# A change to a kernel

A Trainium2 kernel in raw Bass. Each change is traced through the code before it is run; then its result is given, and at the end why.

## The inputs

From the reference program:

~~~python
kernel_name = 'mk_gps_d1_gnn_r8_7e26f8'
~~~

The reference program's inputs, by name, type and shape:

~~~text
x: float32 [6250, 256]
src: int32 [206250]
dst: int32 [206250]
L0_gnn_W: float32 [256, 256]
L0_gnn_attn_l: float32 [1, 8, 32]
L0_gnn_attn_r: float32 [1, 8, 32]
L0_gnn_bias: float32 [256]
L0_mix_W_qkv: float32 [256, 768]
L0_mix_b_qkv: float32 [768]
L0_mix_W_out: float32 [256, 256]
L0_mix_b_out: float32 [256]
L0_ffn_Wr: float32 [256, 8]
L0_ffn_br: float32 [8]
L0_ffn_W1: float32 [8, 256, 512]
L0_ffn_b1: float32 [8, 512]
L0_ffn_W2: float32 [8, 512, 256]
L0_ffn_b2: float32 [8, 256]
L0_ffn_gamma: float32 [256]
L0_ffn_beta: float32 [256]
~~~

## The kernel

This version passes the check below. Parts that the changes do not touch are left out, as marked.

~~~python
import math
from contextlib import ExitStack
import concourse.bass as bass
from concourse import mybir
F32 = mybir.dt.float32
BF16 = mybir.dt.bfloat16
I32 = mybir.dt.int32
ALU = mybir.AluOpType
ACT = mybir.ActivationFunctionType
AX = mybir.AxisListType
RMAX = bass.bass_isa.ReduceOp.max
P = 128
N = 6250
C = 256
H = 8
HC = C // H
KC = C // P
NT = -(-N // P)
LAST = N - (NT - 1) * P
E = 206250
G = 2
EG = G * P
U = -(-E // EG)
STEPS = U + NT - 1
SB = 4
LAG = 2
TB = SB * G
NB = -(-STEPS // SB)
A1 = 8
Q_MID = 2
R3 = 3
IT = NB // R3
KCH = -(-(NB * SB + SB) // P)
KS = KCH * P
UCH = -(-U // P)
NONE = 16384
TW = C + H
PARTS = 3
AW = 2 * H
NE = 8
F = 512
FC = F // P
TOP = 2
CAPACITY = float(math.ceil(N * 1.25 / NE))
SLOPE = 0.2
LN_EPS = 1e-5
EPS_DIV = 1e-7
EPS_NORM = 1e-12
TINY = 1e-30
SPREAD = 40.0
BIG = 1e30
XP = 7
NXP = NT // XP
XH = 4 * XP
XD = NT - 10
FG = 3
HB = [2, 3, 7, 2, 3, 7, 2, 3]
HB_BEFORE = [-1, 0, -2] + [f - 2 for f in range(3, len(HB))]
NG = NT // FG
A2_LAST = NT - 1
KV = A2_LAST + 1
B_FIRST = KV + 1
B_LAST = B_FIRST + (NT - 1) // R3
assert NB == IT * R3 + 1 and NT == FG * NG + 1 and (NT - 1) % R3 == 0 and (NT - 1) % A1 == 0 and B_LAST < IT
assert NT == 3 * A1 * Q_MID + 1
def wait(eng, sem, count):
    if isinstance(count, int) and count <= 0:
        return
    eng.wait_ge(sem, count)
class Chain:
    def __init__(self, eng, sem, base=0):
        self.eng, self.sem, self.n = eng, sem, base
    def __call__(self, ins):
        ins.then_inc(self.sem, 1)
        self.n = self.n + 1
        self.eng.wait_ge(self.sem, self.n)
def build(nc, x, src, dst, W, attn_l, attn_r, gnn_bias, W_qkv, b_qkv, W_out, b_out,
          Wr, br, W1, b1, W2, b2, gamma, beta, out):
    h_tab = nc.dram_tensor("h_tab", [NT * P, TW], F32).ap()
    xx_d = nc.dram_tensor("xx_d", [NT, P, 2 * C], F32).ap()
    xn_d, xnt_d = xx_d[:, :, 0:C], xx_d[:, :, C:2 * C]
    q2t_d = nc.dram_tensor("q2t_d", [NT, P, C], F32).ap()
    with ExitStack() as ctx:
        def sb(name, shape, dt=F32):
            return ctx.enter_context(nc.sbuf_tensor(name, shape, dt))
        def sem(name):
            return ctx.enter_context(nc.semaphore(name))
        def sems(name, n):
            return [sem(f"{name}{i}") for i in range(n)]
        bank = [ctx.enter_context(nc.psum_tensor(f"bank{i}", [P, 512], F32)) for i in range(8)]
        X = sb("X", [P, NT, C])
        acc = sb("acc", [P, NT * TW])
        WORK = R3 * TB * (TW + P + P // 2)
        work = sb("work", [P, WORK])
        a2c = sb("a2c", [P, NT * AW])
        a2p = sb("a2p", [P, NT * PARTS * AW], BF16)
        a1t = sb("a1t", [P, NT, H])
        cols = sb("cols", [P, 2 * KS * G])
        srcT = cols[:, 0:KS * G].bitcast(I32)
        dstT = cols[:, KS * G:2 * KS * G]
        t_acc = sb("t_acc", [1, KS], I32)
        t_a2c = sb("t_a2c", [1, KS], I32)
        idx = sb("idx", [P, R3, TB], I32)
        zb = sb("zb", [P, R3, 3, TB * H])
        ident = sb("ident", [P, P])
        iota_p = sb("iota_p", [P, P])
        ones = sb("ones", [P, P])
        wg = sb("wg", [P, KC, C + 2 * H])
        wqkv = sb("wqkv", [P, KC, 3 * C])
        kx = sb("kx", [P, KC, C + 2])
        wout = kx[:, :, 0:C]
# ... lines 112 to 143 left out
        RW = TB * TW
        ring = [work[:, q * RW:(q + 1) * RW].rearrange("p (j w) -> p j w", w=TW) for q in range(R3)]
        s0 = R3 * RW
        hot = [work[:, s0 + q * TB * P:s0 + (q + 1) * TB * P].rearrange("p (j d) -> p j d", d=P)
               for q in range(R3)]
        s1 = s0 + R3 * TB * P
        hotT = [work[:, s1 + q * TB * P // 2:s1 + (q + 1) * TB * P // 2].bitcast(BF16).rearrange("p (j d) -> p j d", d=P)
                for q in range(R3)]
# ... lines 152 to 159 left out
        o = 0
        def view(n):
            nonlocal o
            o += n
            return work[:, o - n:o]
# ... lines 165 to 171 left out
        ucol = view(KCH)
# ... lines 173 to 175 left out
        ucol_i = view(KCH).bitcast(I32)
        iotai = cmp.bitcast(I32)
        urow = view(2 * KS).rearrange("p (a n) -> p a n", a=2)
        f_src = view(KCH * EG).rearrange("p (c e) -> p c e", e=EG)
        f_dst = view(KCH * EG).rearrange("p (c e) -> p c e", e=EG)
        g_src, g_dst = (f.bitcast(I32) for f in (f_src, f_dst))
        assert o <= WORK, (o, WORK)
        A_COLS = A1 * (2 * C + C + 2 * H)
        o = 0
        def early(n):
            nonlocal o
            o += n
            return acc[:, o - n:o]
# ... lines 189 to 207 left out
        def acc_tile(t):
            return acc[:, t * TW:(t + 1) * TW]
# ... lines 210 to 226 left out
        f_ready = sem("f_ready")
# ... lines 228 to 235 left out
        wvo_made = sem("wvo_made")
# ... lines 237 to 250 left out
        c_ready = sem("c_ready")
# ... lines 252 to 255 left out
        seg_spread = sem("seg_spread")
        seg_own = sem("seg_own")
        idx_ready = sem("idx_ready")
        step_begun = sem("step_begun")
        gathered = sems("gathered", R3)
        hot_ready = sem("hot_ready")
        hot_turned = sem("hot_turned")
        hotT_kept = sem("hotT_kept")
        a2c_picked = sem("a2c_picked")
        z_own = sem("z_own")
        u_ready = sem("u_ready")
        ex_ready = sem("ex_ready")
        den_ready = sem("den_ready")
        msg_ready = sem("msg_ready")
# ... lines 270 to 321 left out
        XC = (NT - 1) // 6
        NX1, NX = 2 * TOP, 2 * TOP + 2
        NWG, NW = 3, 9
        TT = 3
        TA = A1 * Q_MID
        def phases(eng, batch):
            def three(i, side, first=False):
                for q in range(R3):
                    batch(i, q, side, first)
            three(0, "qk")
            with eng.Fori(1, A2_LAST) as i:
                three(i, "qk")
            three(A2_LAST, "qk")
            three(KV, "kv")
            three(B_FIRST, "mix", True)
            with eng.Fori(B_FIRST + 1, B_LAST) as i:
                three(i, "mix")
            three(B_LAST, "mix_end")
            with eng.Fori(B_LAST + 1, IT) as i:
                three(i, "")
            batch(IT, 0, "", False)
        def first_pass(eng, tile):
            for p in range(A1):
                tile(p, p, 0)
            for p in range(A1):
                tile((Q_MID - 1) * A1 + p, p, Q_MID - 1)
            yield
            with eng.Fori(Q_MID, NT // A1) as i:
                for p in range(A1):
                    tile(i * A1 + p, p, i)
            tile(NT - 1, 0, NT // A1)
        def table_chunks(t):
            n = t - (TA - TT) if isinstance(t, int) else -1
            return range(KCH * n // TT, KCH * (n + 1) // TT) if 0 <= n < TT else ()
        def all_stored(eng, sems_):
            for p in range(A1):
                eng.wait_ge(sems_[p], 16 * ((NT - 1 - p) // A1 + 1))
        @block.sync
        def _(sp):
            sp.wait_ge(lastd_clear, 1)
            for c in range(UCH):
                n = min(P, U - c * P)
                sp.dma_start(lastd[0:n, c:c + 1], dst[c * P:c * P + n, EG - 1:EG],
                             allow_slow_non_contiguous=True).then_inc(lastd_loaded, 16)
            for c in range(6):
                sp.dma_start(X[:, c * XC:(c + 1) * XC, :], xv[:, c * XC:(c + 1) * XC, :]).then_inc(x_loaded[c], 16)
            sp.wait_ge(dve_own, 1)
            sp.dma_start(X[0:LAST, NT - 1, :], x[(NT - 1) * P:N, :]).then_inc(x_loaded[6], 16)
            def tile(t, p, n):
                sp.wait_ge(xnt_kept, t + 1)
                sp.dma_start(xx_d[bass.ds(t, 1)].rearrange("o p c -> p (o c)"), xx_a[p]).then_inc(xx_stored[p], 16)
                sp.wait_ge(h_kept, t + 1)
                sp.dma_start(h_tab[bass.ds(t * P, P), :], h_a[p][:, 0:TW]).then_inc(h_stored[p], 16)
            for _ in first_pass(sp, tile):
                pass
            all_stored(sp, xx_stored)
            def store_q2t(t):
                sp.wait_ge(q2t_kept, t + 1)
                sp.dma_start(q2t_d[bass.ds(t, 1)].rearrange("o p c -> p (o c)"),
                             q2t_c[:].rearrange("p k n -> p (k n)")).then_inc(q2t_stored, 16)
            def batch(i, q, side, first):
                if side == "qk" and q == 0:
                    wait(sp, qk_made, i)
                    sp.dma_start(xnt_c[:].rearrange("p k n -> p (k n)"),
                                 xnt_d[bass.ds(i, 1)].rearrange("o p c -> p (o c)")).then_inc(xnt_loaded, 16)
                    wait(sp, kx_added, i)
                    sp.sem_inc(load_begun, 1)
                    sp.dma_start(xn_c[:, 0:C], xn_d[bass.ds(i, 1)].rearrange("o p c -> p (o c)")).then_inc(xn_loaded, 16)
                    if not (isinstance(i, int) and i == 0):
                        store_q2t(i - 1)
                if side == "kv" and q == 0:
                    store_q2t(NT - 1)
                if side == "mix" or (side == "mix_end" and q == 0):
                    t = (i - B_FIRST) * R3 + q
                    if first and q == 0:
                        sp.wait_ge(q2t_stored, 16 * NT)
                        sp.wait_ge(q2_turned, NT)
                    wait(sp, mix_made, t - R3 + 1)
                    sp.dma_start(mix_in[q][0], xnt_d[bass.ds(t, 1)].rearrange("o p c -> p (o c)")).then_inc(mix_loaded[q], 16)
                    sp.dma_start(mix_in[q][1], q2t_d[bass.ds(t, 1)].rearrange("o p c -> p (o c)")).then_inc(mix_loaded[q], 16)
            phases(sp, batch)
            sp.wait_ge(x2_ready, 1)
            sp.dma_start(gb[:, 0, :], gamma.unsqueeze(0).to_broadcast([P, C])).then_inc(e_loaded, 16)
            sp.dma_start(gb[:, 1, :], beta.unsqueeze(0).to_broadcast([P, C])).then_inc(e_loaded, 16)
            sp.wait_ge(route_ready, 1)
            which = [sp.value_load(route_i[0:1, e:e + 1], min_val=0, max_val=NE - 1) for e in range(TOP)]
            for e, n in enumerate(which):
                sp.dma_start(w1_sb[:, e], W1[bass.ds(n, 1)].rearrange("o (k p) f -> p (o k) f", p=P)).then_inc(w1_loaded, 16)
                sp.dma_start(b1_sb[:, e, :], b1[bass.ds(n, 1)].rearrange("o (f p) -> p (o f)", p=P),
                             allow_slow_non_contiguous=True).then_inc(w1_loaded, 16)
            for e, n in enumerate(which):
                sp.dma_start(b2r[:, e, :], b2[bass.ds(n, 1)]).then_inc(e_loaded, 16)
                sp.dma_start(w2_sb[:, e], W2[bass.ds(n, 1)].rearrange("o (f p) d -> p (o f) d", p=P)).then_inc(e_loaded, 16)
            def store(g, p):
                sp.wait_ge(y_ready, g + 1)
                if isinstance(g, int) and g == NG:
                    sp.dma_start(out[g * FG * P:N, :], y[p][0:LAST, 0, :]).then_inc(out_stored[p], 16)
                    return
                sp.dma_start(out[bass.ds(g * FG * P, FG * P), :].rearrange("(t p) c -> p t c", p=P),
                             y[p][:, :, :]).then_inc(out_stored[p], 16)
# ... lines 422 to 428 left out
        def _(pool):
            nc.gpsimd.memset(ident[:], 0.0).then_inc(id_set, 1)
            nc.gpsimd.memset(ones[:], 1.0).then_inc(id_set, 1)
            pool.wait_ge(id_set, 1)
            nc.gpsimd.affine_select(out=ident[:], in_=ident[:], compare_op=ALU.not_equal, fill=1.0, base=0,
                                    pattern=[[-1, P]], channel_multiplier=1).then_inc(id_set, 1)
            nc.gpsimd.iota(iotai, pattern=[[1, KS]], base=0, channel_multiplier=0).then_inc(iota_set, 1)
            nc.gpsimd.iota(kcol.bitcast(I32), pattern=[[P, KCH]], base=0, channel_multiplier=1).then_inc(iota_set, 1)
            nc.gpsimd.iota(uio.bitcast(I32), pattern=[[P, UCH]], base=0, channel_multiplier=1).then_inc(iota_set, 1)
            nc.gpsimd.memset(acc[:, A_COLS:], 0.0).then_inc(acc_zero, 1)
            pool.wait_ge(ucol_ready, 1)
            for c in range(KCH):
                for g, table in ((g_src, src), (g_dst, dst)):
                    nc.gpsimd.indirect_dma_start(
                        out=g[:, c, :], out_offset=None, in_=table,
                        in_offset=bass.IndirectOffsetOnAxis(ap=ucol_i[:, c:c + 1], axis=0)).then_inc(steps_gathered, 16)
            pl = nc.gpsimd
            link = Chain(pool, pool_own)
            w4 = wqkv[:, :, 0:2 * C].rearrange("p k (a n) -> p k a n", a=2)
            pool.wait_ge(w_summed, 2)
            link(pl.tensor_scalar(small[:, 8:12], small[:, 0:4], -1.0 / C, None, ALU.mult))
            link(pl.tensor_scalar(small[0:1, 12:14], small[0:1, 4:6], -1.0 / C, None, ALU.mult))
# ... lines 451 to 455 left out
            link(pl.memset(xn_c[:, C:C + 1], 1.0))
            pool.sem_inc(wqk_ready, 1)
            pool.wait_ge(ext_ready, 1)
            nc.gpsimd.partition_all_reduce(amax[:, 1, :], amax[:, 0, :], P, RMAX).then_inc(ext_all, 1)
            for stored in (h_stored, xx_stored):
                all_stored(pool, stored)
            def batch(i, q, side, first):
                b = i * R3 + q
                pool.wait_ge(idx_ready, b + 1)
                for j in range(TB):
                    if j % G == 0:
                        wait(pool, summed, SB * (b - R3) + j // G + 1)
                        pool.sem_inc(step_begun, 1)
                    nc.gpsimd.indirect_dma_start(
                        out=ring[q][:, j, :], out_offset=None, in_=h_tab,
                        in_offset=bass.IndirectOffsetOnAxis(ap=idx[:, q, j:j + 1], axis=0)).then_inc(gathered[q], 16)
                if isinstance(i, int) and i == 0 and q == R3 - 1:
                    pool.wait_ge(flag_ready, 1)
                    wide = pool.value_load(flag[0:1, 0:1], min_val=0, max_val=1)
                    with pool.If(wide > 0):
                        seg_gathers()
            def seg_gathers():
                with pool.Fori(0, NB * TB) as j:
                    pool.wait_ge(seg_hot, j + 1)
                    nc.gpsimd.tensor_copy(seg_i[:], srcT[:, bass.ds(j, 1)]).then_inc(seg_idx, 1)
                    pool.wait_ge(seg_idx, j + 1)
                    pool.sem_inc(seg_begun, 1)
                    nc.gpsimd.indirect_dma_start(
                        out=seg_rows, out_offset=None, in_=h_tab,
                        in_offset=bass.IndirectOffsetOnAxis(ap=seg_i[:, 0:1], axis=0)).then_inc(seg_in, 16)
                pool.wait_ge(seg_hot, NB * TB + 1)
            phases(pool, batch)
            def stage(g, p, n):
                wait(pool, x2_turned, g - 1)
                a3 = acc[:].rearrange("p (t w) -> p t w", w=TW)
                nc.gpsimd.tensor_copy(x2s[p][:, 0:n, :], a3[:, bass.ds(g * FG, n), 0:C]).then_inc(x2_staged, 1)
            pool.wait_ge(x2_ready, XD)
            pool.wait_ge(x2_late, NT - XD)
            stage(0, 0, FG)
            stage(1, 1, FG)
# ... lines 496 to 500 left out
        def _(act):
# ... lines 502 to 516 left out
            def root(n, r):
                act.wait_ge(var_ready, n + 1)
                nc.scalar.activation(r, r, ACT.Sqrt).then_inc(root_ready, 1)
            root(0, rstd[:, 0:TA])
            def turned_xn(t, p, n):
                act.wait_ge(xn_turned, t + 1)
                wait(act, h_made, t - A1 + 1)
                wait(act, xx_stored[p], n * 16)
                nc.scalar.copy(xnt_a[p].rearrange("p k n -> p (k n)"), bank[p % 2][:, 0:C]).then_inc(xnt_kept, 1)
            def tile(t, p, n):
                if not (isinstance(t, int) and t in (TA - 1, NT - 1)):
                    turned_xn(t + 1, (p + 1) % A1, n + (p + 1) // A1)
                act.wait_ge(h_made, t + 1)
                wait(act, h_stored[p], n * 16)
                wait(act, a_kept, t - A1 + 1)
                nc.scalar.copy(h_a[p], bank[2 + p % 2][:, 0:C + 2 * H]).then_inc(h_kept, 1)
                for c in table_chunks(t):
                    act.wait_ge(steps_turned, c + 1)
# ... lines 535 to 540 left out
            for _ in first_pass(act, tile):
                root(1, rstd[:, TA:NT])
                turned_xn(TA, 0, Q_MID)
            act.wait_ge(steps_kept, 2 * KCH)
            def index(b, q):
                nc.scalar.copy(idx[:, q, :], srcT[:, bass.ds(b * TB, TB)]).then_inc(idx_ready, 1)
            def turned(b, q):
                wait(act, a2c_picked, b - R3 + 1)
                for k in range(2):
                    act.wait_ge(hot_turned, b * 2 + k + 1)
                    nc.scalar.copy(hotT[q][:, k * 4:k * 4 + 4, :].rearrange("p j d -> p (j d)"),
                                   bank[0][:]).then_inc(hotT_kept, 1)
            def weights(b, q):
                act.wait_ge(u_ready, b + 1)
                u = zb[:, q, 0, :].rearrange("p (j h) -> p j h", h=H)
                nc.scalar.activation(pk_ex, u, ACT.Exp).then_inc(ex_ready, 1)
                nc.scalar.activation(ring[q][:, :, C:TW], u, ACT.Exp).then_inc(den_ready, 1)
            for q in range(R3):
                index(q, q)
            act.wait_ge(wvt_turned, 1)
            nc.scalar.copy(wvT.rearrange("p k n -> p (k n)"), bank[5][:]).then_inc(wvt_kept, 1)
            for stored in (h_stored, xx_stored):
                all_stored(act, stored)
            act.wait_ge(a_kept, NT)
            act.wait_ge(acc_zero, 1)
            nc.scalar.copy(acc[:, 0:A_COLS], acc[:, A_COLS:2 * A_COLS]).then_inc(acc_zero, 1)
            act.wait_ge(hot_ready, 1)
            turned(0, 0)
            weights(0, 0)
            def batch(i, q, side, first):
                b = i * R3 + q
                last = isinstance(i, int) and i == IT
                if not last:
                    act.wait_ge(gathered[q], 16 * TB * (i + 1))
                    index(b + R3, q)
                    turned(b + 1, (q + 1) % R3)
                    weights(b + 1, (q + 1) % R3)
                if side == "qk":
                    if q == 1:
                        act.wait_ge(qk_made, i + 1)
                        wait(act, q2_turned, i)
                        nc.scalar.activation(q2[:], bank[5][:, 0:C], ACT.Square, accum_out=qs[:, 0:1]).then_inc(q2_squared, 1)
                        nc.scalar.activation(k2[:], bank[5][:, C:2 * C], ACT.Square, accum_out=qs[:, 1:2]).then_inc(q2_squared, 1)
                    if q == 2:
                        act.wait_ge(k2_ready, i + 1)
                        nc.scalar.activation(sq[:], q2[:], ACT.Square, accum_out=nq[:, bass.ds(i, 1)]).then_inc(k2_squared, 1)
                        act.wait_ge(k2_squared, i * 2 + 1)
                        nc.scalar.activation(sq[:], k2[:], ACT.Square).then_inc(k2_squared, 1)
                if (side == "qk" and q == 0 and not (isinstance(i, int) and i == 0)):
                    keep_q2t(i - 1)
                if side == "kv" and q == 0:
                    keep_q2t(NT - 1)
                    act.wait_ge(k2_squared, 2 * NT)
                    nc.scalar.activation(nq[:], nq[:], ACT.Sqrt).then_inc(roots, 1)
                    act.wait_ge(kx_kept, 1)
                    nc.scalar.activation(small[:, 16:16 + KC], kx[:, :, C + 1], ACT.Sqrt).then_inc(roots, 1)
                if side == "kv" and q == 1:
                    act.wait_ge(kx_turned, 1)
                    nc.scalar.copy(wqkv[:].rearrange("p k n -> p (k n)")[:, 0:2 * C], bank[5][:]).then_inc(kxt_kept, 1)
            def keep_q2t(t):
                act.wait_ge(q2_turned, t + 1)
                wait(act, q2t_stored, 16 * t)
                nc.scalar.copy(q2t_c[:].rearrange("p k n -> p (k n)"), bank[5][:, 0:C]).then_inc(q2t_kept, 1)
            phases(act, batch)
            for n, (a, e, e_act) in enumerate(((0, XH, XH), (XH, NT, XD))):
# ... lines 606 to 610 left out
            act.wait_ge(mean_made, 1)
            nc.scalar.copy(sq[0:1, :], bank[0][0:1, 0:C]).then_inc(mean_kept, 1)
            act.wait_ge(mean_made, 2)
            nc.scalar.copy(mcol[:], bank[1][:, 16:16 + KC]).then_inc(mean_kept, 1)
            act.wait_ge(soft_in, 1)
            nc.scalar.activation(route[:, 2, :], route[:, 1, :], ACT.Exp).then_inc(soft_out, 1)
# ... lines 617 to 620 left out
            def x2_out(g, p, n):
                act.wait_ge(x2_turned, g + 1)
                for k in range(KC):
                    nc.scalar.copy(x2t[p][:, k, 0:n * P], bank[k][:, 0:n * P]).then_inc(x2t_kept, 1)
            def hidden(g, p, n, roots=True):
                for f in range(TOP * FC):
                    if f == FC and roots:
                        root(g + 2, ysc[:, p, 5, :])
                    act.wait_ge(hid_made, g * (TOP * FC) + f + 1)
                    nc.scalar.activation(hT[p][:, f, 0:n * P], bank[HB[f]][:, 0:n * P], ACT.Gelu,
                                         bias=b1_sb[:, f // FC, f % FC:f % FC + 1]).then_inc(hid_kept, 1)
# ... lines 632 to 645 left out
        def _(pe):
# ... lines 647 to 657 left out
            def xn_in(t, p):
                pe.wait_ge(xn_ready, t + 1)
                wait(pe, xnt_kept, t - 1)
                for k in range(KC):
                    ins = turn(bank[p % 2][:, k * P:(k + 1) * P], xn_a[p][:, k * P:(k + 1) * P], ident[:])
                ins.then_inc(xn_turned, 1)
            def tile(t, p, n):
                if not (isinstance(t, int) and t in (TA - 1, NT - 1)):
                    xn_in(t + 1, (p + 1) % A1)
                pe.wait_ge(xnt_kept, t + 1)
                wait(pe, h_kept, t - 1)
                for k in range(KC):
                    ins = mm(bank[2 + p % 2][:, 0:C + 2 * H], xnt_a[p][:, k, :], wg[:, k, :], start=(k == 0), stop=(k == KC - 1))
                ins.then_inc(h_made, 1)
                for c in table_chunks(t):
                    if c == 0:
                        pe.wait_ge(f_ready, 2)
                    wait(pe, steps_kept, 2 * (c - 1))
                    for a, f in enumerate((f_src, f_dst)):
                        for g in range(G):
# ... lines 678 to 693 left out
                       start=(d == 0), stop=(d == KC - 1))
            pe.wait_ge(bvx_ready, 1)
            pe.wait_ge(t_ready, 1)
            for d in range(KC):
                ins = mm(bank[7][:, 0:C], bvx[:, d, :], wout[:, d, :], start=(d == 0), stop=(d == KC - 1))
            ins.then_inc(wvo_made, 1)
            def turned(b, q, k):
                if k == 0:
                    pe.wait_ge(hot_ready, b + 1)
                wait(pe, hotT_kept, b * 2 + k)
                for j in range(4):
                    ins = turn(bank[0][:, j * P:(j + 1) * P], hot[q][:, k * 4 + j, :], ident[:])
                ins.then_inc(hot_turned, 1)
            def pick(b, q):
                _, ts = nc.values_load_multi_w_load_instructions(
                    t_a2c[0:1, bass.ds(b * SB, SB)], engines=[mybir.EngineType.PE], min_val=0,
                    max_val=(NT - 1) * PARTS * AW, skip_runtime_bounds_check_because="steps' node tiles are clamped")
                pe.wait_ge(hotT_kept, b * 2 + 2)
                wait(pe, u_ready, b)
                for j in range(TB):
                    for k in range(PARTS):
                        ins = mm(bank[2][:, j * AW:(j + 1) * AW], hotT[q][:, j, :],
                                 a2p[:, bass.ds(ts[j // G] + k * AW, AW)], start=(k == 0), stop=(k == PARTS - 1))
                ins.then_inc(a2c_picked, 1)
            pe.wait_ge(h_kept, NT)
            turned(0, 0, 0)
            turned(0, 0, 1)
            pe.wait_ge(wvo_kept, 1)
            pe.wait_ge(flag_ready, 1)
            wide = pe.value_load(flag[0:1, 0:1], min_val=0, max_val=1)
            with pe.If(wide > 0):
                with pe.Fori(0, NB * TB) as j:
                    pe.wait_ge(seg_hot, j + 2)
# ... lines 727 to 730 left out
                    ins.then_inc(seg_spread, 1)
                pe.wait_ge(seg_spread, NB * TB)
            pe.wait_ge(t_ready, 1)
            pe.wait_ge(c_ready, 1)
            pick(0, 0)
            pe.wait_ge(wqk_ready, 1)
            def batch(i, q, side, first):
                b = i * R3 + q
                last = isinstance(i, int) and i == IT
                if not last:
                    turned(b + 1, (q + 1) % R3, 0)
                for s in range(SB):
                    if s % 2 == 0:
                        pe.wait_ge(msg_ready, b * 2 + s // 2 + 1)
                    if s == 0:
                        pe.wait_ge(den_ready, b + 1)
                    wait(pe, added, b * SB + s - 1)
                    for g in range(G):
                        ins = mm(bank[3 + s % 2][:, 0:TW], hot[q][:, s * G + g, :], ring[q][:, s * G + g, :],
                                 start=(g == 0), stop=(g == G - 1))
                    ins.then_inc(summed, 1)
                    if s == 0 and not last:
                        turned(b + 1, (q + 1) % R3, 1)
                    if s == 1 and not last:
                        pick(b + 1, (q + 1) % R3)
                if side == "qk":
                    if q == 0:
                        pe.wait_ge(xnt_loaded, (i + 1) * 16)
                        wait(pe, q2t_kept, i)
                        mm(bank[5][:], ones[0:1, :], bqk[:].rearrange("a k n -> a (k n)"), start=True, stop=False)
                        for k in range(KC):
# ... lines 762 to 793 left out
                if side == "mix" or (side == "mix_end" and q == 0):
# ... lines 795 to 799 left out
                    xt, q2t = (a.rearrange("p (k n) -> p k n", k=KC) for a in mix_in[q])
                    wait(pe, mix_added, t * 2)
                    mm(bank[5][:, 0:C], ones[0:1, :], rows[0:1, 2, :], start=True, stop=False)
                    for k in range(KC):
# ... lines 804 to 808 left out
            def x2_in(g, p, n):
                pe.wait_ge(x2_staged, g + 1)
                wait(pe, x2t_kept, g * KC)
                for k in range(KC):
                    for j in range(n):
                        ins = turn(bank[k][:, j * P:(j + 1) * P], x2s[p][:, j, k * P:(k + 1) * P], ident[:])
                ins.then_inc(x2_turned, 1)
# ... lines 816 to 839 left out
            def hidden(g, p, n):
                pe.wait_ge(x2t_kept, (g + 1) * KC)
                for f in range(TOP * FC):
                    before = HB_BEFORE[f]
                    wait(pe, hid_kept, g * (TOP * FC) + before)
                    for k in range(KC):
                        ins = mm(bank[HB[f]][:, 0:n * P], w1_sb[:, f // FC, k, (f % FC) * P:(f % FC + 1) * P],
                                 x2t[p][:, k, 0:n * P], start=(k == 0), stop=(k == KC - 1))
                    ins.then_inc(hid_made, 1)
            def down(g, p, n):
                pe.wait_ge(hid_kept, (g + 1) * (TOP * FC))
                for j in range(n):
                    wait(pe, y_added, g * FG + j - FG + 1)
                    for f in range(TOP * FC):
                        ins = mm(bank[4 + j][:, 0:C], hT[p][:, f, j * P:(j + 1) * P], w2_sb[:, f // FC, f % FC, :],
                                 start=(f == 0), stop=(f == TOP * FC - 1))
                    ins.then_inc(y_made, 1)
# ... lines 857 to 859 left out
            pe.wait_ge(b2_ready, 1)
            mm(bank[6][:, 0:C], ones[0:1, :], b2r[0:1, 2, :], start=True, stop=True).then_inc(b2_made, 1)
            pe.wait_ge(w2_scaled, 1)
            for g in range(2):
# ... lines 864 to 878 left out
        def _(dve):
            v = nc.vector
            own = Chain(dve, dve_own)
            def ln_stats(link, n, st, s, m, r):
                v.tensor_tensor(s[1], st[:, :, 2], st[:, :, 5], ALU.add).then_inc(link.sem, 1)
                v.tensor_tensor(s[2], st[:, :, 1], st[:, :, 4], ALU.add).then_inc(link.sem, 1)
                link.n = link.n + 2
                link(v.tensor_tensor(s[0], st[:, :, 1], st[:, :, 4], ALU.subtract))
                link(v.scalar_tensor_tensor(out=s[0], in0=s[0], scalar=C / 4.0, in1=s[0], op0=ALU.mult, op1=ALU.mult))
                v.tensor_scalar(m, s[2], 0.5, None, ALU.mult).then_inc(link.sem, 1)
                link.n = link.n + 1
                link(v.tensor_tensor(s[1], s[1], s[0], ALU.add))
                v.tensor_scalar(r, s[1], 1.0 / C, LN_EPS, ALU.mult, ALU.add).then_inc(var_ready, 1)
                dve.wait_ge(root_ready, n + 1)
                link(v.reciprocal(r, r))
            own(v.memset(X[:, NT - 1, :], 0.0))
            v.memset(lastd, 1 << 20).then_inc(lastd_clear, 1)
            dve.wait_ge(iota_set, 3)
            v.tensor_copy(iota_p[:], iotai[:, 0:P])
            v.tensor_copy(kio, iotai).then_inc(dve_own, 1)
            own.n += 1
            own(v.tensor_copy(ucol, kcol.bitcast(I32)))
            v.tensor_copy(kcol, ucol)
            own(v.tensor_copy(tcol[:, 0:UCH], uio.bitcast(I32)))
            dve.wait_ge(lastd_loaded, 16 * UCH)
            dve.wait_ge(lastd_clear, 1)
            own(v.tensor_scalar(lastt, lastd, 7, None, ALU.arith_shift_right))
            own(v.tensor_scalar(fcol, lastt, float(NT - 1), None, ALU.min))
            own(v.tensor_tensor(fcol, fcol, tcol[:, 0:UCH], ALU.add))
            own(v.tensor_scalar(cmp, kio, fcol[:, 0:1], None, ALU.is_gt))
# ... lines 909 to 912 left out
            def measure(c):
                dve.wait_ge(x_loaded[c], 16)
                for t in range(c * XC, min((c + 1) * XC, NT)):
                    v.bn_stats(stat[:, t, :], X[:, t, :]).then_inc(x_measured, 1)
# ... lines 917 to 930 left out
            dve.wait_ge(u_counted, 1)
            v.tensor_scalar(ucol, bank[6][:, 0:KCH], float(U), None, ALU.min).then_inc(dve_own, 1)
            own(v.tensor_copy(urow[0:1, 0, 0:KS // 2], bank[7][0:1, 8:8 + KS // 2]))
            own.n += 1
            own(v.tensor_copy(urow[0:1, 0, KS // 2:KS], bank[6][0:1, 8:8 + KS // 2]))
            v.tensor_copy(ucol_i, ucol).then_inc(ucol_ready, 1)
            own(v.tensor_tensor(tcol, kcol, bank[6][:, 0:KCH], ALU.subtract))
            own(v.tensor_scalar(tcol, tcol, float(NT - 1), float(P), ALU.min, ALU.mult))
            own(v.tensor_tensor(urow[0:1, 1, :], kio[0:1, :], urow[0:1, 0, :], ALU.subtract))
            own(v.tensor_scalar(urow[0:1, 1, :], urow[0:1, 1, :], float(NT - 1), None, ALU.min))
            v.tensor_scalar(t_acc[:], urow[0:1, 1, :], float(TW), None, ALU.mult).then_inc(dve_own, 1)
            own.n += 1
            own(v.tensor_scalar(t_a2c[:], urow[0:1, 1, :], float(PARTS * AW), None, ALU.mult))
# ... lines 944 to 949 left out
            def tile(t, p, n):
                wait(dve, xn_turned, t - A1 + 1)
                wait(dve, xx_stored[p], n * 16)
                v.tensor_scalar(xn_a[p].unsqueeze(1), X[:, bass.ds(t, 1), :], mean[:, bass.ds(t, 1)],
                                rstd[:, bass.ds(t, 1)], ALU.subtract, ALU.mult).then_inc(xn_ready, 1)
                if isinstance(t, int) and t == 0:
                    dve.wait_ge(x_loaded[2], 16)
# ... lines 957 to 966 left out
                if isinstance(t, int) and t == TA - A1:
                    dve.wait_ge(w_loaded, 16 * NW)
                    v.tensor_reduce(small[:, 0:4].rearrange("p (k a) -> p k a", a=2),
                                    wqkv[:, :, 0:2 * C].rearrange("p k (a n) -> p k a n", a=2), AX.X, ALU.add).then_inc(w_summed, 1)
                    v.tensor_reduce(small[0:1, 4:6], bqk[:], AX.X, ALU.add).then_inc(w_summed, 1)
                if not (isinstance(t, int) and t < 3):
                    keep(t - 3, (p - 3) % A1)
            def keep(t, p):
                dve.wait_ge(h_kept, t + 1)
                v.tensor_copy(a1t[:, bass.ds(t, 1), :], h_a[p][:, C:C + H].unsqueeze(1))
                v.tensor_copy(a2c[:, bass.ds(t * AW, H)], h_a[p][:, C + H:C + 2 * H]).then_inc(a_kept, 1)
            def convert():
                dve.wait_ge(steps_gathered, 16 * 2 * KCH)
                v.tensor_copy(f_src.rearrange("p c e -> p (c e)"), g_src.rearrange("p c e -> p (c e)")).then_inc(f_ready, 1)
                for c in range(KCH):
                    ins = v.tensor_scalar(f_dst[:, c, :], g_dst[:, c, :], tcol[:, c:c + 1], None, ALU.subtract)
                ins.then_inc(f_ready, 1)
            early_tiles = True
            for _ in first_pass(dve, tile):
                early_tiles = False
                v.bn_stats(stat[:, NT - 1, :], X[:, NT - 1, :]).then_inc(x_measured, 1)
                dve.wait_ge(x_measured, NT)
                ln_stats(own, 1, stat[:, TA:NT, :], [sc[:, n, TA:NT] for n in range(4)], mean[:, TA:NT], rstd[:, TA:NT])
            for t in range(NT - 3, NT):
                keep(t, t % A1)
            dve.wait_ge(a_kept, NT)
            v.tensor_reduce(amax[:, 0, 0:H], a1t[:].rearrange("p t h -> p h t"), AX.X, ALU.max).then_inc(dve_own, 1)
            own.n += 1
            own(v.tensor_reduce(amax[:, 2, 0:H], a1t[:].rearrange("p t h -> p h t"), AX.X, ALU.min))
            own(v.tensor_scalar(amax[:, 0, H:2 * H], amax[:, 2, 0:H], -1.0, None, ALU.mult))
            dve.sem_inc(ext_ready, 1)
            def one_hots(b, q):
                wait(dve, summed, (b - R3 + 1) * SB)
                v.tensor_tensor(hot[q], iota_b.unsqueeze(1).to_broadcast([P, TB, P]),
                                dstT[:, bass.ds(b * TB, TB)].unsqueeze(2).to_broadcast([P, TB, P]),
                                ALU.is_equal).then_inc(hot_ready, 1)
            own(v.tensor_copy(iota_b, iota_p[:]))
            dve.wait_ge(steps_kept, 2 * KCH)
            one_hots(0, 0)
            one_hots(1, 1)
            dve.wait_ge(wvo_made, 1)
            own(v.tensor_copy(wvo[:].rearrange("p k n -> p (k n)"), bank[4][:]))
            own(v.tensor_copy(bvo[:], bank[7][:, 0:C]))
            own(v.tensor_tensor(rows[:, 2, :], rows[:, 0, :], rows[:, 1, :], ALU.add))
            own(v.tensor_tensor(rows[:, 2, :], rows[:, 2, :], bvo[0:1, :], ALU.add))
# ... lines 1012 to 1016 left out
            own(v.tensor_tensor(amax[:, 3, 0:H], amax[:, 1, 0:H], amax[:, 1, H:2 * H], ALU.add))
            v.tensor_copy(cz, amax[:, 1, 0:H].unsqueeze(1).to_broadcast([P, NT, H])).then_inc(dve_own, 1)
            own.n += 1
            own(v.tensor_reduce(amax[:, 3, H:H + 1], amax[:, 3, 0:H], AX.X, ALU.max))
# ... lines 1021 to 1023 left out
            with dve.If(wide > 0):
                for stored in (h_stored, xx_stored):
                    all_stored(dve, stored)
                dve.wait_ge(steps_kept, 2 * KCH)
                dve.wait_ge(acc_zero, 2)
                seg = acc[:].rearrange("p (t w) -> p t w", w=TW)[:, :, C:TW]
# ... lines 1030 to 1032 left out
                with dve.Fori(0, NB * SB) as k:
                    t = dve.value_load(t_acc[0:1, bass.ds(k, 1)], min_val=0, max_val=(NT - 1) * TW)
                    for g in range(G):
# ... lines 1036 to 1039 left out
                        v.tensor_tensor(seg_diag, ident[:].unsqueeze(1).to_broadcast([P, H, P]),
                                        seg_rows[:, C:TW].unsqueeze(2).to_broadcast([P, H, P]), ALU.mult).then_inc(seg_hot, 1)
                        dve.wait_ge(seg_spread, j + 1)
                        link(v.tensor_scalar(seg_mask, bank[2][:, 0:P], -1.0, BIG, ALU.add, ALU.mult))
# ... lines 1044 to 1063 left out
                all_stored(dve, stored)
            dve.wait_ge(acc_zero, 2)
            def exponents(b, q, n):
                dve.wait_ge(gathered[q], n * 16 * TB)
                dve.wait_ge(a2c_picked, b + 1)
                z = [zb[:, q, k, :].rearrange("p (j h) -> p j h", h=H) for k in range(3)]
                pk = bank[2][:, 0:TB * AW].rearrange("p (j a) -> p j a", a=AW)
                link = Chain(dve, z_own, b * 3)
                link(v.tensor_tensor(z[0], ring[q][:, :, C:TW], pk[:, :, 0:H], ALU.add))
                link(v.scalar_tensor_tensor(out=z[1], in0=z[0], scalar=SLOPE, in1=z[0], op0=ALU.mult, op1=ALU.max))
                link(v.tensor_tensor(z[2], z[1], pk[:, :, H:AW], ALU.subtract))
                v.tensor_scalar(z[0], z[2], 0.0, None, ALU.min).then_inc(u_ready, 1)
            exponents(0, 0, 1)
            def batch(i, q, side, first):
                b = i * R3 + q
                last = isinstance(i, int) and i == IT
                begin = isinstance(i, int) and i == 0 and q == 0
                before = 0 if begin else LAG
                _, ts = nc.values_load_multi_w_load_instructions(
                    t_acc[0:1, bass.ds(b * SB - before, before + SB - LAG)], engines=[mybir.EngineType.DVE], min_val=0,
                    max_val=(NT - 1) * TW, skip_runtime_bounds_check_because="steps' node tiles are clamped")
                def scale(k):
                    m = ring[q][:, k * 4:k * 4 + 4, 0:C].rearrange("p j (h c) -> p j h c", h=H)
                    ex = pk_ex[:, k * 4:k * 4 + 4, :].unsqueeze(3).to_broadcast([P, 4, H, HC])
                    v.tensor_tensor(m, m, ex, ALU.mult).then_inc(msg_ready, 1)
                def add(s):
                    n = b * SB + s
                    dve.wait_ge(summed, n + 1)
                    wait(dve, added, n)
                    a = acc[:, bass.ds(ts[s + before], TW)]
                    v.tensor_tensor(a, bank[3 + s % 2][:, 0:TW], a, ALU.add).then_inc(added, 1)
                dve.wait_ge(ex_ready, b + 1)
                scale(0)
                if not begin:
                    add(-2)
                scale(1)
                if not begin:
                    add(-1)
                if not last:
                    one_hots(b + 2, (q + 2) % R3)
                if side == "mix" and first and q == 0:
                    dve.wait_ge(kvw_made, 1)
                    for k in range(KC):
                        own(v.scalar_tensor_tensor(out=kvw[:, k, :], in0=bvo[:], scalar=kx[:, k, C:C + 1],
                                                   in1=bank[6 + k][:, 0:C], op0=ALU.mult, op1=ALU.add))
                        own(v.tensor_scalar(kvw[:, k, :], kvw[:, k, :], small[:, 20 + k:21 + k], 1.0 / math.sqrt(N),
                                            ALU.mult, ALU.mult))
                    dve.sem_inc(kvw_ready, 1)
                if side == "mix" or (side == "mix_end" and q < 2):
                    t = (i - B_FIRST) * R3 + q - 1
                    if not (first and q == 0):
                        dve.wait_ge(mix_made, t + 1)
                        xt = X[:, bass.ds(t, 1), :]
                        v.tensor_tensor(xt, xt, bank[5][:, 0:C].unsqueeze(1), ALU.add).then_inc(mix_added, 1)
                        dve.wait_ge(mix_added, t * 2 + 1)
                        v.scalar_tensor_tensor(out=xt, in0=bank[6][:, 0:C].unsqueeze(1), scalar=nq[:, bass.ds(t, 1)],
# ... lines 1120 to 1144 left out
            for n in range(NB * SB - LAG, NB * SB):
# ... lines 1146 to 1148 left out
                a = acc[:, bass.ds(t, TW)]
                v.tensor_tensor(a, bank[3 + n % 2][:, 0:TW], a, ALU.add).then_inc(added, 1)
            a3 = acc[:].rearrange("p (t w) -> p t w", w=TW)
            dve.wait_ge(added, NB * SB)
            den = a3[:, :, C:TW]
            own(v.tensor_scalar(a1t[:], den, TINY, None, ALU.max))
# ... lines 1155 to 1179 left out
            def r(n, w=NE):
                return route[0:1, n, 0:w]
# ... lines 1182 to 1241 left out
                def wide(a):
                    return a.unsqueeze(1).to_broadcast([P, n, C])
# ... lines 1244 to 1262 left out
_IN = ['x', 'src', 'dst', 'L0_gnn_W', 'L0_gnn_attn_l', 'L0_gnn_attn_r', 'L0_gnn_bias', 'L0_mix_W_qkv', 'L0_mix_b_qkv',
       'L0_mix_W_out', 'L0_mix_b_out', 'L0_ffn_Wr', 'L0_ffn_br', 'L0_ffn_W1', 'L0_ffn_b1', 'L0_ffn_W2', 'L0_ffn_b2',
       'L0_ffn_gamma', 'L0_ffn_beta']
def kernel(**inputs):
# ... lines 1267 to 1271 left out
    for name in _IN:
# ... lines 1273 to 1278 left out
        args.append(nc.dram_tensor(name, a.shape, mybir.dt.from_np(a.dtype), kind="ExternalInput").ap())
    args.append(nc.dram_tensor("out", (N, C), F32, kind="ExternalOutput").ap())
# ... lines 1281 to 1284 left out
~~~

## The check

Each version is built for the chip and then run in the instruction-level simulator with its race detector on. The run must end, and the outputs must be finite and agree with the reference within bounds. A version can fail by a data race, a semaphore race, a deadlock, NaN or inf, wrong values, a read of memory that it has not written, or a refusal by the build. The simulator fills memory that was never written with NaN and refuses most reads of bytes that still belong to an earlier tile.

## Change 1, to the kernel above

~~~diff
--- before.py
+++ after.py
@@ -79,6 +79,7 @@
     h_tab = nc.dram_tensor("h_tab", [NT * P, TW], F32).ap()
     xx_d = nc.dram_tensor("xx_d", [NT, P, 2 * C], F32).ap()
     xn_d, xnt_d = xx_d[:, :, 0:C], xx_d[:, :, C:2 * C]
+    dst_d = nc.dram_tensor("dst_d", [KS, EG], BF16).ap()
     q2t_d = nc.dram_tensor("q2t_d", [NT, P, C], F32).ap()
     with ExitStack() as ctx:
         def sb(name, shape, dt=F32):
@@ -102,6 +103,8 @@
         t_a2c = sb("t_a2c", [1, KS], I32)
         idx = sb("idx", [P, R3, TB], I32)
         zb = sb("zb", [P, R3, 3, TB * H])
+        zs = sb("zs", [P, TB, AW])
+        pcol = sb("pcol", [P, 1])
         ident = sb("ident", [P, P])
         iota_p = sb("iota_p", [P, P])
         ones = sb("ones", [P, P])
@@ -179,6 +182,7 @@
         f_src = view(KCH * EG).rearrange("p (c e) -> p c e", e=EG)
         f_dst = view(KCH * EG).rearrange("p (c e) -> p c e", e=EG)
         g_src, g_dst = (f.bitcast(I32) for f in (f_src, f_dst))
+        b_dst = view(KCH * EG // 2).bitcast(BF16).rearrange("p (c e) -> p c e", e=EG)
         assert o <= WORK, (o, WORK)
         A_COLS = A1 * (2 * C + C + 2 * H)
         o = 0
@@ -259,8 +263,10 @@
         step_begun = sem("step_begun")
         gathered = sems("gathered", R3)
         hot_ready = sem("hot_ready")
-        hot_turned = sem("hot_turned")
-        hotT_kept = sem("hotT_kept")
+        dst_kept = sem("dst_kept")
+        dst_stored = sem("dst_stored")
+        dst_in = sems("dst_in", R3)
+        hotT_ready = sem("hotT_ready")
         a2c_picked = sem("a2c_picked")
         z_own = sem("z_own")
         u_ready = sem("u_ready")
@@ -375,11 +381,27 @@
             for _ in first_pass(sp, tile):
                 pass
             all_stored(sp, xx_stored)
+            def load_dst(b, q):
+                sp.dma_start(hotT[q].rearrange("p j e -> p (j e)"),
+                             dst_d[bass.ds(b * SB, SB)].rearrange("s e -> (s e)").unsqueeze(0).to_broadcast([P, SB * EG])
+                             ).then_inc(dst_in[q], 16)
+            sp.wait_ge(dst_kept, 1)
+            sp.dma_start(dst_d.rearrange("(c p) e -> p c e", p=P), b_dst).then_inc(dst_stored, 16)
+            sp.wait_ge(dst_stored, 16)
+            sp.wait_ge(wvo_made, 1)
+            load_dst(0, 0)
+            sp.wait_ge(c_ready, 1)
+            load_dst(1, 1)
+            load_dst(2, 2)
             def store_q2t(t):
                 sp.wait_ge(q2t_kept, t + 1)
                 sp.dma_start(q2t_d[bass.ds(t, 1)].rearrange("o p c -> p (o c)"),
                              q2t_c[:].rearrange("p k n -> p (k n)")).then_inc(q2t_stored, 16)
             def batch(i, q, side, first):
+                b = i * R3 + q
+                if not (isinstance(i, int) and i == IT):
+                    sp.wait_ge(a2c_picked, b + 1)
+                    load_dst(b + R3, q)
                 if side == "qk" and q == 0:
                     wait(sp, qk_made, i)
                     sp.dma_start(xnt_c[:].rearrange("p k n -> p (k n)"),
@@ -400,6 +422,8 @@
                     sp.dma_start(mix_in[q][0], xnt_d[bass.ds(t, 1)].rearrange("o p c -> p (o c)")).then_inc(mix_loaded[q], 16)
                     sp.dma_start(mix_in[q][1], q2t_d[bass.ds(t, 1)].rearrange("o p c -> p (o c)")).then_inc(mix_loaded[q], 16)
             phases(sp, batch)
+            for q in range(R3):
+                sp.wait_ge(dst_in[q], 16 * (IT + 1))
             sp.wait_ge(x2_ready, 1)
             sp.dma_start(gb[:, 0, :], gamma.unsqueeze(0).to_broadcast([P, C])).then_inc(e_loaded, 16)
             sp.dma_start(gb[:, 1, :], beta.unsqueeze(0).to_broadcast([P, C])).then_inc(e_loaded, 16)
@@ -459,6 +483,7 @@
             nc.gpsimd.partition_all_reduce(amax[:, 1, :], amax[:, 0, :], P, RMAX).then_inc(ext_all, 1)
             for stored in (h_stored, xx_stored):
                 all_stored(pool, stored)
+            pool.wait_ge(dst_stored, 16)
             def batch(i, q, side, first):
                 b = i * R3 + q
                 pool.wait_ge(idx_ready, b + 1)
@@ -544,12 +569,6 @@
             act.wait_ge(steps_kept, 2 * KCH)
             def index(b, q):
                 nc.scalar.copy(idx[:, q, :], srcT[:, bass.ds(b * TB, TB)]).then_inc(idx_ready, 1)
-            def turned(b, q):
-                wait(act, a2c_picked, b - R3 + 1)
-                for k in range(2):
-                    act.wait_ge(hot_turned, b * 2 + k + 1)
-                    nc.scalar.copy(hotT[q][:, k * 4:k * 4 + 4, :].rearrange("p j d -> p (j d)"),
-                                   bank[0][:]).then_inc(hotT_kept, 1)
             def weights(b, q):
                 act.wait_ge(u_ready, b + 1)
                 u = zb[:, q, 0, :].rearrange("p (j h) -> p j h", h=H)
@@ -564,8 +583,6 @@
             act.wait_ge(a_kept, NT)
             act.wait_ge(acc_zero, 1)
             nc.scalar.copy(acc[:, 0:A_COLS], acc[:, A_COLS:2 * A_COLS]).then_inc(acc_zero, 1)
-            act.wait_ge(hot_ready, 1)
-            turned(0, 0)
             weights(0, 0)
             def batch(i, q, side, first):
                 b = i * R3 + q
@@ -573,7 +590,6 @@
                 if not last:
                     act.wait_ge(gathered[q], 16 * TB * (i + 1))
                     index(b + R3, q)
-                    turned(b + 1, (q + 1) % R3)
                     weights(b + 1, (q + 1) % R3)
                 if side == "qk":
                     if q == 1:
@@ -697,27 +713,17 @@
             for d in range(KC):
                 ins = mm(bank[7][:, 0:C], bvx[:, d, :], wout[:, d, :], start=(d == 0), stop=(d == KC - 1))
             ins.then_inc(wvo_made, 1)
-            def turned(b, q, k):
-                if k == 0:
-                    pe.wait_ge(hot_ready, b + 1)
-                wait(pe, hotT_kept, b * 2 + k)
-                for j in range(4):
-                    ins = turn(bank[0][:, j * P:(j + 1) * P], hot[q][:, k * 4 + j, :], ident[:])
-                ins.then_inc(hot_turned, 1)
             def pick(b, q):
                 _, ts = nc.values_load_multi_w_load_instructions(
                     t_a2c[0:1, bass.ds(b * SB, SB)], engines=[mybir.EngineType.PE], min_val=0,
                     max_val=(NT - 1) * PARTS * AW, skip_runtime_bounds_check_because="steps' node tiles are clamped")
-                pe.wait_ge(hotT_kept, b * 2 + 2)
+                pe.wait_ge(hotT_ready, b + 1)
                 wait(pe, u_ready, b)
                 for j in range(TB):
-                    for k in range(PARTS):
-                        ins = mm(bank[2][:, j * AW:(j + 1) * AW], hotT[q][:, j, :],
-                                 a2p[:, bass.ds(ts[j // G] + k * AW, AW)], start=(k == 0), stop=(k == PARTS - 1))
+                    ins = mm(bank[2][:, j * PARTS * AW:(j + 1) * PARTS * AW], hotT[q][:, j, :],
+                             a2p[:, bass.ds(ts[j // G], PARTS * AW)], start=True, stop=True)
                 ins.then_inc(a2c_picked, 1)
             pe.wait_ge(h_kept, NT)
-            turned(0, 0, 0)
-            turned(0, 0, 1)
             pe.wait_ge(wvo_kept, 1)
             pe.wait_ge(flag_ready, 1)
             wide = pe.value_load(flag[0:1, 0:1], min_val=0, max_val=1)
@@ -738,7 +744,7 @@
                 b = i * R3 + q
                 last = isinstance(i, int) and i == IT
                 if not last:
-                    turned(b + 1, (q + 1) % R3, 0)
+                    pick(b + 1, (q + 1) % R3)
                 for s in range(SB):
                     if s % 2 == 0:
                         pe.wait_ge(msg_ready, b * 2 + s // 2 + 1)
@@ -749,10 +755,6 @@
                         ins = mm(bank[3 + s % 2][:, 0:TW], hot[q][:, s * G + g, :], ring[q][:, s * G + g, :],
                                  start=(g == 0), stop=(g == G - 1))
                     ins.then_inc(summed, 1)
-                    if s == 0 and not last:
-                        turned(b + 1, (q + 1) % R3, 1)
-                    if s == 1 and not last:
-                        pick(b + 1, (q + 1) % R3)
                 if side == "qk":
                     if q == 0:
                         pe.wait_ge(xnt_loaded, (i + 1) * 16)
@@ -899,6 +901,7 @@
             own.n += 1
             own(v.tensor_copy(ucol, kcol.bitcast(I32)))
             v.tensor_copy(kcol, ucol)
+            v.tensor_copy(pcol[:], ucol[:, 0:1])
             own(v.tensor_copy(tcol[:, 0:UCH], uio.bitcast(I32)))
             dve.wait_ge(lastd_loaded, 16 * UCH)
             dve.wait_ge(lastd_clear, 1)
@@ -981,6 +984,8 @@
                 for c in range(KCH):
                     ins = v.tensor_scalar(f_dst[:, c, :], g_dst[:, c, :], tcol[:, c:c + 1], None, ALU.subtract)
                 ins.then_inc(f_ready, 1)
+                dve.wait_ge(f_ready, 2)
+                v.tensor_copy(b_dst.rearrange("p c e -> p (c e)"), f_dst.rearrange("p c e -> p (c e)")).then_inc(dst_kept, 1)
             early_tiles = True
             for _ in first_pass(dve, tile):
                 early_tiles = False
@@ -1001,6 +1006,9 @@
                                 dstT[:, bass.ds(b * TB, TB)].unsqueeze(2).to_broadcast([P, TB, P]),
                                 ALU.is_equal).then_inc(hot_ready, 1)
             own(v.tensor_copy(iota_b, iota_p[:]))
+            def transposed(b, q, n):
+                dve.wait_ge(dst_in[q], n * 16)
+                v.tensor_scalar(hotT[q], hotT[q], pcol[:], None, ALU.is_equal).then_inc(hotT_ready, 1)
             dve.wait_ge(steps_kept, 2 * KCH)
             one_hots(0, 0)
             one_hots(1, 1)
@@ -1067,12 +1075,15 @@
                 dve.wait_ge(gathered[q], n * 16 * TB)
                 dve.wait_ge(a2c_picked, b + 1)
                 z = [zb[:, q, k, :].rearrange("p (j h) -> p j h", h=H) for k in range(3)]
-                pk = bank[2][:, 0:TB * AW].rearrange("p (j a) -> p j a", a=AW)
-                link = Chain(dve, z_own, b * 3)
-                link(v.tensor_tensor(z[0], ring[q][:, :, C:TW], pk[:, :, 0:H], ALU.add))
+                pk = bank[2][:, 0:TB * PARTS * AW].rearrange("p (j k a) -> p j a k", k=PARTS, a=AW)
+                link = Chain(dve, z_own, b * 4)
+                link(v.tensor_reduce(zs[:], pk, AX.X, ALU.add))
+                link(v.tensor_tensor(z[0], ring[q][:, :, C:TW], zs[:, :, 0:H], ALU.add))
                 link(v.scalar_tensor_tensor(out=z[1], in0=z[0], scalar=SLOPE, in1=z[0], op0=ALU.mult, op1=ALU.max))
-                link(v.tensor_tensor(z[2], z[1], pk[:, :, H:AW], ALU.subtract))
+                link(v.tensor_tensor(z[2], z[1], zs[:, :, H:AW], ALU.subtract))
                 v.tensor_scalar(z[0], z[2], 0.0, None, ALU.min).then_inc(u_ready, 1)
+            transposed(0, 0, 1)
+            transposed(1, 1, 1)
             exponents(0, 0, 1)
             def batch(i, q, side, first):
                 b = i * R3 + q
@@ -1101,6 +1112,7 @@
                     add(-1)
                 if not last:
                     one_hots(b + 2, (q + 2) % R3)
+                    transposed(b + 2, (q + 2) % R3, i + 1 if q < 1 else i + 2)
                 if side == "mix" and first and q == 0:
                     dve.wait_ge(kvw_made, 1)
                     for k in range(KC):
~~~

### Trace

**1. Hunks in order.**
- DRAM `dst_d` [KS, EG] BF16.
- SBUF `zs` [P, 8, 16] and `pcol` [P, 1].
- `b_dst`, a view carved from `work`, 896 fp32 words.
- Semaphores `hot_turned`/`hotT_kept` out; `dst_kept`, `dst_stored`, `dst_in[3]`, `hotT_ready` in.
- SP: stores `b_dst`, broadcasts rows into `hotT[q]`, reloads per batch, final waits.
- Pool: waits for `dst_stored`.
- ACT: `turned` and its `hot_ready` wait removed.
- PE: `turned` removed; `pick` does one 48-column matmul per j into bank 2 and moves to the start of the batch.
- DVE: fills `pcol` and `b_dst`, adds `transposed`; `exponents` reduces into `zs`, base `b * 4`.

**2. Sizes.** NT = 49, U = 806, STEPS = 854, NB = 214, IT = 71, KCH = 7, KS = 896. A `load_dst` row is SB*EG = 1024 elements, equal to TB*P of `hotT[q]`. The largest load is b + R3 = 215, rows 860 to 863, below 896. All in bounds.

**3. Value precision.** Does BF16 spoil the compare? Integers 0 to 127 are exact in BF16; 128 and above cannot round below 128, and negatives stay negative. `pcol` copies `ucol[:, 0:1]`, which holds the iota p, after `own(v.tensor_copy(ucol, ...))` has waited and before `ucol` is overwritten from bank 6. It is an fp32 [P, 1] scalar. `transposed` works in place on identical patterns. Values are right.

**4. Bank 2.** `pick` writes 8*48 = 384 columns, inside 512. Each j has `start=True` on its own columns and nothing accumulates later, so clearing the bank's bits does no harm; the Trainium skill says `first_mm` clears bits and not data. `a2p` holds the three parts of a node tile contiguously, as the old `ts + k * AW` indexing shows. `"p (j k a) -> p j a k"` puts k innermost, and the reduce yields [P, 8, 16]. Only one PSUM input is used. `pick(b)` waits for `u_ready` >= b, which follows the reduce of b-1. Four links match base `b * 4`. This closes.

**5. Slot reuse of `hotT`.** Batch 0, q = 0: SP waits for `a2c_picked` >= 1, then loads batch 3 into slot 0. `transposed(3, 0, 2)` in DVE batch 1 wants `dst_in[0]` >= 32: initial 16 plus this one. Middle trip i = 10, q = 0: `transposed(32, 2, 11)` wants 176, namely the initial load plus ten reloads. Last: i = 70, q = 2 gives `transposed(214, 1, 72)`, wanting 1152; slot 1 gets 1 + 71 loads. One load at a time is in flight per slot, since the next follows a `pick` that followed `transposed`. No semaphore ambiguity.

**6. Deadlock?** PE batch b begins with `pick(b+1)`, needing `hotT_ready` >= b+2 (DVE batch b-1) and `u_ready` >= b+1 (exponents(b)). DVE batch b's `transposed(b+2)` needs the load SP issues in its batch b-1, which needs `pick(b-1)`. PE batch b-1's last matmuls need adds 0 and 1 of DVE batch b-1, none needing PE batch b. SP at (i, 0) can also sit at `kx_added`, `qk_made` and `q2t_kept`; its next load, 3i+4, is first needed in DVE batch 3i+2. `q2t_kept` comes from ACT (i, 0), earlier. Where `kx_added` is incremented is left out. No cycle shows in the printed lines.

**7. Who protects `b_dst` until it is stored?** The write is in `convert`: `v.tensor_copy(b_dst..., f_dst...).then_inc(dst_kept, 1)`. The read is SP's DMA `sp.dma_start(dst_d..., b_dst).then_inc(dst_stored, 16)`, issued only after all first-pass stores and `all_stored(sp, xx_stored)`. `b_dst` aliases `work`, so later tenants must wait for `dst_stored`. Pool does, before gathering into `ring`, words 0 to 6335. SP does, before `load_dst` into `hotT`, words 9408 to 10943. Between them lies `hot`: slot 0 at 6336 to 7359, slot 1 at 7360 to 8383, slot 2 at 8384 to 9407.

**8. Where does `b_dst` lie?** Printed views ahead of it: `ucol` 7, `ucol_i` 7, `urow` 1792, `f_src` 1792, `f_dst` 1792, total 5390. The lines defining `kio` and `cmp` are left out. Both are KS = 896 wide by use (`kio[0:1, :]` minus a KS row; `cmp` compares `kio`), and `iotai = cmp.bitcast(I32)` sits inside this view section. With those two in `work`, `b_dst` starts near 7182 plus a few dozen small columns and ends near 8100: the end of `hot[0]` and much of `hot[1]`. More generally, any hidden total from about 50 to about 2990 words puts part of it in slots 0 or 1.

**9. Is the DVE write to `hot` held back?** After the first pass DVE runs `dve.wait_ge(a_kept, NT)`, three small reduction/scale ops, the `iota_b` copy, `dve.wait_ge(steps_kept, 2 * KCH)`, then `one_hots(0, 0)` and `one_hots(1, 1)`. In `one_hots`, `wait(dve, summed, (b - R3 + 1) * SB)` has counts -8 and -4, so it returns without waiting. `steps_kept` guarded `f_src` and `f_dst`, because PE and ACT were their last readers. It says nothing of the new DMA reader. No printed DVE wait names `dst_stored`.

**10. Could another chain order them?** SP issues the store only when the last xx store has completed and after waiting for `h_kept` NT. DVE's `a_kept` NT follows that same `h_kept`, independently of the completion of the last xx store. The skill gives a DMA about 2 µs of fixed cost, mostly completion; DVE's few small ops take no account of it. The `hot` write can precede or overlap the read of `b_dst`. DVE's later waits on stored xx tables come after these two one-hots. The suspicion stands: DVE write against DMA read of the same SBUF words, unordered.

**11. Rest.** The tail waits `dst_in[q]` >= 16*72, which matches the load counts. Removing ACT's `hot_ready` wait leaves `weights(0, 0)` on `u_ready`. `hotT` loads start after `wvo_made`, and slots 1 and 2 after `c_ready`.

**12. Weighing.** The arithmetic, slot counts and bank use hold. The fault expected first is the unordered reuse of `b_dst`'s words by `one_hots(0, 0)`/`one_hots(1, 1)` while SP's store may be reading. If it slipped by, wrong destinations would follow. The one reservation is the hidden view sizes, which the visible widths strongly suggest place it in `hot`. The forecast is a data race.

Verdict before the run: it fails with a data race (chance of passing: 14 in 100).

### Result

The version failed with a data race.

~~~text
RaceCondition: Single-core race (core 0)
READ(work) without proper synchronization with prior op WRITE(work) which is DVE instruction #266, but this READ is only synchronized with DVE instructions through #252. The current op is SDMA packets on HWDGE queue of SP (qSPDynamicHW) engines 0,1,2,3,4,5,6,7,8,9,10,11,12,13,14,15 (#112 on engine 0).
Prior Instruction I-5589 : DVE TensorTensor out=[dt.float32@work_set+7360:[[10944, 128], [1, 1024]]] in=[dt.float32@bank1_set+256:[[512, 128], [0, 8], [1, 128]], dt.float32@cols_set+1800:[[3584, 128], [1, 8], [0, 128]]] op=AluOpType.is_equal  update:S[hot_ready]++1
Current Instruction I-282 :  SP DMACopy wait:S[dst_kept]>=1 out=[dt.bfloat16@dst_d_set:[[256, 128], [32768, 7], [1, 256]]] in=[dt.bfloat16@work_set+16496:[[21888, 128], [256, 7], [1, 256]]] queue=qSPDynamicHW mode=Copy oob_is_err=True cce_op=AluOpType.bypass single_packet=False ant_dge_precooked=True  update:S[dst_stored]+=16
~~~

## Trying a fix

Step 9 found it. The WRITE at word 7360 is `one_hots(1, 1)`, filling 7360 to 8383. The READ is SP's store of `b_dst`: BF16 offset 16496 is word 8248, reaching 9143. DVE needs a `dst_stored` wait; it also covers slot 2.

~~~diff
--- before.py
+++ after.py
@@ -1011,4 +1011,5 @@
                 v.tensor_scalar(hotT[q], hotT[q], pcol[:], None, ALU.is_equal).then_inc(hotT_ready, 1)
             dve.wait_ge(steps_kept, 2 * KCH)
+            dve.wait_ge(dst_stored, 16)
             one_hots(0, 0)
             one_hots(1, 1)
~~~

All one-hots now follow the full 16 increments of the store, so slots 1 and 2 are free of its reads. No cycle shows: SP's store needs `dst_kept` and first-pass results that DVE has already supplied, and nothing after these one-hots. The remaining risk is an alias among left-out views under the early `hotT` loads, or a second fault in the reordered PE work. The printed waits there appear sufficient. Chance of passing: 80 in 100.

The patched version passed the check.

The run confirms that with the wait the check finds no race and no deadlock; the patched version was not run on a chip. The patch cures the fault. "It also covers slot 2" is true but was not needed: `one_hots(2, 2)` already followed the store through `transposed(0, 0, 1)` and `dst_in`. The wait also holds `one_hots(0, 0)`, whose slot misses `b_dst`; placed between the two calls it would order the reported pair just as well and leave `one_hots(0, 0)` unheld.

## Why change 1 failed

The rule, from the code and the message: a word may be overwritten only when the write is ordered after every earlier read of it has finished. Before the change, `dve.wait_ge(steps_kept, 2 * KCH)` was enough, since its full count follows PE's reads of `f_src` and `f_dst` (the lines that raise it are left out); the new reader is a DMA with a semaphore of its own. A chip could be harmed: the Trainium skill's architecture page says engines synchronize only through semaphores, and here one-hot bytes could go into `dst_d` (not run).

The trace in hindsight. The forecast was right, by the right cause; steps 9 and 10 decided it. Step 8 is false where it puts `b_dst` "near 7182 plus a few dozen small columns", ending "near 8100: the end of `hot[0]` and much of `hot[1]`". It lies in the last 136 words of `hot[1]` and 760 words of `hot[2]`, with none in `hot[0]`. Views ahead of it took 2858 words beyond the printed 5390, 1066 more than the two guessed widths; step 8 rested on those left-out lines, but its range of 50 to 2990 holds. Step 12's "`one_hots(0, 0)`/`one_hots(1, 1)`" is thus half false: `one_hots(0, 0)` misses `b_dst`. Step 9 calls ACT a last reader of `f_src` and `f_dst`; of PE and ACT, the printed lines show only PE taking them up, and ACT's lines are left out. Step 6's absence of a cycle is supported by the patched version's run.

To carry over. When a change adds a DMA read of a scratch view that later work reuses, find every later writer of those words and check that each is ordered after that read has finished, for instance by waiting for the DMA's full completion count, itself or through a chain of waits as `one_hots(2, 2)` is; the older readers' semaphore alone does not give that order.
